# A change to a kernel

A Trainium2 kernel in raw Bass. Each change is traced through the code before it is run; then its result is given, and at the end why.

## The inputs

The reference program's inputs, by name, type and shape:

~~~text
L0_attn_x: float32 [8, 256, 512]
L0_attn_Wq: float32 [512, 512]
L0_attn_Wk: float32 [512, 128]
L0_attn_Wv: float32 [512, 128]
L0_attn_Wo: float32 [512, 512]
L0_ffn_W_base: float32 [512, 512]
L0_ffn_b_base: float32 [512]
L0_ffn_W_router: float32 [8, 512]
L0_ffn_b_router: float32 [8]
L0_ffn_lora_A: float32 [8, 512, 16]
L0_ffn_lora_B: float32 [8, 16, 512]
L1_attn_wq: float32 [512, 4096]
L1_attn_wk: float32 [512, 1024]
L1_attn_wv: float32 [512, 1024]
L1_attn_wo: float32 [4096, 512]
L1_ffn_W1: float32 [512, 2048]
L1_ffn_fc1_bias: float32 [2048]
L1_ffn_W2: float32 [2048, 512]
L1_ffn_fc2_bias: float32 [512]
~~~

## The kernel

This version passes the check below. Parts that the changes do not touch are left out, as marked.

~~~python
import numpy as np
import concourse.bass as bass
from concourse import mybir
from contextlib import ExitStack
F32 = mybir.dt.float32
F32R = mybir.dt.float32r
ALU = mybir.AluOpType
ACT = mybir.ActivationFunctionType
AX = mybir.AxisListType
P = 128
D = 512
KT = D // P
B, S = 8, 256
TT = S // P
# ... lines 15 to 17 left out
def product(pe, out, w, x, first=True, last=True):
    pe.matmul(out, w[0], x[0], start=first, stop=False)
    pe.matmul(out, w[0], x[1], start=False, stop=False)
    return pe.matmul(out, w[1], x[0], start=False, stop=last)
# ... lines 22 to 28 stand in the diff
    SCALE = 0.25
    VC = 32
    with ExitStack() as ctx:
        def sb(name, shape, dt=F32):
            return ctx.enter_context(nc.sbuf_tensor("l0_" + name, shape, dt))
        def sem(name):
            return ctx.enter_context(nc.semaphore("l0_" + name))
        def pair(name, shape):
            return sb(name + "_hi", shape, F32R), sb(name + "_lo", shape, F32R)
        raw = stage[:].bitcast(F32).rearrange("p (k c) -> p k c", k=KT)
        AFTER = 2 * KT * P
        x2T = tuple(stage[:, AFTER + i * KT * S:AFTER + (i + 1) * KT * S].rearrange("p (k t) -> p k t", k=KT) for i in range(2))
        Wqkv, Wo, Wb, Lb = (pair("Wqkv", [P, KT, QW + 2 * KW]), pair("Wo", [P, KT, D]), pair("Wb", [P, KT, D]), pair("Lb", [P, D]))
        Lr = sb("Lr", [P, KT, P + E])
        b_base, b_router, invk = sb("b_base", [P, D]), sb("b_router", [P, E]), sb("invk", [P, E])
        cos, sin = sb("cos", [P, TT, HD]), sb("sin", [P, TT, HD])
        ident_r, mhalf = sb("ident_r", [P, P], F32R), sb("mhalf", [P, 1])
# ... lines 46 to 52 stand in the diff
        V = sb("V", [P, TT, G, VC])
        gate = sb("gate", [P, 3])
        p, nmax = sb("p", [P, 2, 2, 3 * P]), sb("nmax", [P, 2, 4])
        pT = sb("pT", [P, 2, 2, 3 * P])
        ot, rinv, Oat = sb("ot", [P, S]), sb("rinv", [P, TT, 4]), sb("Oat", [P, TT, H, HD])
        OT, x1T32, x1T = pair("OT", [P, KT, S]), sb("x1T32", [P, KT, S]), pair("x1T", [P, KT, S])
        stats, mv = sb("stats", [P, TT, 6]), sb("mv", [P, TT, 2])
        veps, rstd = sb("veps", [P, TT]), sb("rstd", [P, TT])
        z, c0, c1, c2, tau = sb("z", [P, TT, E]), sb("c0", [P, TT, 12]), sb("c1", [P, TT, 12]), sb("c2", [P, TT, 12]), sb("tau", [P, TT])
        c3, hw, hwT = sb("c3", [P, TT, E]), sb("hw", [P, TT, P]), pair("hwT", [P, S])
        bank = ctx.enter_context(nc.psum_tensor("l0_bank", [P, 8, D], F32))
        SB, TB, OB, F0, F1, F2 = 0, 2, 4, 5, 6, 7
        QB = {(0, 0): F2, (1, 0): F0, (0, 1): F0, (1, 1): F0, (2, 0): F0, (2, 1): F2, (3, 0): F0, (3, 1): F1}
        KB = {(0, 0): F2, (0, 1): F2, (1, 0): F2, (1, 1): F1}
        QI = {kt: i for i, kt in enumerate(QB)}
        dve_zeroed, consts_in, xt_in, x_in, raw_in, zeroed = (
            sem("dve_zeroed"), sem("consts_in"), sem("xt_in"), sem("x_in"), sem("raw_in"), sem("zeroed"))
        w_hi, w_lo, ident_set, xs_hi, xs_lo, q_done = (
            sem("w_hi"), sem("w_lo"), sem("ident_set"), sem("xs_hi"), sem("xs_lo"), sem("q_done"))
        kv_done, q_parts, k_parts, v_staged, q_rot, k_rot = (
            sem("kv_done"), sem("q_parts"), sem("k_parts"), sem("v_staged"), sem("q_rot"), sem("k_rot"))
        q_hi, q_lo, k_hi, k_lo, q_turned, k_turned = (
            sem("q_hi"), sem("q_lo"), sem("k_hi"), sem("k_lo"), sem("q_turned"), sem("k_turned"))
        qt_done, k_set, v_set, s_done, masked = (
            sem("qt_done"), sem("k_set"), sem("v_set"), sem("s_done"), sem("masked"))
        exp_done, p_turned, pT_done, pv_done, ot_done = (
            sem("exp_done"), sem("p_turned"), sem("pT_done"), sem("pv_done"), sem("ot_done"))
        o_turned, rinv_done, o_out, oT_turned, oT_hi, oT_lo = (
            sem("o_turned"), sem("rinv_done"), sem("o_out"), sem("oT_turned"), sem("oT_hi"), sem("oT_lo"))
        r_done, added, stats_done, aggr_done, veps_done, rstd_done = (
            sem("r_done"), sem("added"), sem("stats_done"), sem("aggr_done"), sem("veps_done"), sem("rstd_done"))
        normed, x1_turned, x1_32, x1_hi, x1_lo, b_added = (
            sem("normed"), sem("x1_turned"), sem("x1_32"), sem("x1_hi"), sem("x1_lo"), sem("b_added"))
        lr_done, routing_steps, hw_done, hw_turned, hwT_hi, hwT_lo = (
            sem("lr_done"), sem("routing_steps"), sem("hw_done"), sem("hw_turned"), sem("hwT_hi"), sem("hwT_lo"))
# ... lines 88 to 93 stand in the diff
            if isinstance(value, int):
                if total is not None:
                    value = min(value, total)
                if value <= 0:
                    return
            eng.wait_ge(semaphore, value)
        def tok(t):
            return slice(t * P, (t + 1) * P)
        def kt_view(ap):
            return ap.rearrange("p (k t) -> p k t", k=KT)
        def stackers(eng):
            def stack_queries(n, t):
                wait(eng, q_parts, 2 * n + 1 + t)
                wait(eng, q_turned, 8 * n)
# ... lines 108 to 112 left out
                eng.tensor_tensor(Qs[t][:, :, 1], rq[:].unsqueeze(2).to_broadcast([P, H, 2, HD]), Qs[t][:, :, 0].bitcast(F32),
                                   ALU.subtract).then_inc(q_lo, 1)
            def stack_keys(n):
                wait(eng, k_parts, n + 1)
                wait(eng, k_turned, 4 * n)
                for t in range(TT):
                    eng.tensor_tensor(Ks[t][:, :, :, 0], rk[:, t].unsqueeze(2).to_broadcast([P, G, 4, HD]),
                                       tk[:, t].unsqueeze(2).to_broadcast([P, G, 4, HD]), ALU.add).then_inc(k_hi, 1)
# ... lines 121 to 123 left out
                for t in range(TT):
                    ins = eng.tensor_tensor(Ks[t][:, :, :, 1], rk[:, t].unsqueeze(2).to_broadcast([P, G, 4, HD]),
                                             Ks[t][:, :, :, 0].bitcast(F32), ALU.subtract)
                ins.then_inc(k_lo, 1)
            return stack_queries, stack_keys
        @block.sync
        def _(sp):
# ... lines 131 to 142 left out
            for i, (src, n) in enumerate(((w_o, D), (w_base, D))):
                sp.wait_ge(w_lo, KT + i)
                sp.dma_start(raw[:, :, 0:n], src).then_inc(raw_in, 16)
            sp.wait_ge(w_lo, KT + 2)
            sp.dma_start(raw[:, 0, 0:D], w_lb).then_inc(raw_in, 16)
            def batch(m, load_x, load_xt):
# ... lines 149 to 151 left out
                for t in range(TT):
                    sp.wait_ge(normed, 4 * m + 3 + t)
                    sp.dma_start(x2[:, m, t], X[:, t]).then_inc(x2_stored, 16)
# ... lines 155 to 182 left out
        def _(pe):
# ... lines 184 to 356 left out
            def batch(b, heads, tails):
                m, n, first = b - 1, b + 1, isinstance(b, int) and b == 0
# ... lines 359 to 460 left out
            def prologue(n):
# ... lines 462 to 471 left out
                turn_queries(n, 0, 1)
                turn_queries(n, 1, 1)
# ... lines 474 to 487 stand in the diff
                base(m, 1, 0)
                base(m, 0, 1)
                turn_weighted(m)
# ... lines 491 to 496 stand in the diff
            wait(pe, ident_set, 1)
            prologue(0)
# ... lines 499 to 509 left out
        def _(act):
            def split_x(n):
                wait(act, xt_in, 16 * n + 16)
                wait(act, q_done, 2 * n)
                wait(act, kv_done, n)
                act.activation(xT[0][:], xT32[:], ACT.Copy).then_inc(xs_hi, 1)
            def stage_values(n):
                wait(act, kv_done, n + 1)
                wait(act, v_set, n)
                v = bank[:, F1, :].rearrange("p (t c) -> p t c", t=TT)[:, :, KW:]
                act.activation(v32[:].rearrange("p t g d -> p t (g d)"), v, ACT.Copy).then_inc(v_staged, 1)
            def set_values(n):
                wait(act, v_staged, n + 1)
                wait(act, pv_done, NP * n)
                act.activation(V[:, :, :, 0:HD], v32[:], ACT.Copy).then_inc(v_set, 1)
            def queries_turned(n, k, t):
                wait(act, q_turned, 8 * n + QI[k, t] + 1)
                wait(act, s_done, NP * n - NP + 4 * k + 4 if not (isinstance(n, int) and n == 0) else 0)
                act.activation(QT[:, 4 * k:4 * k + 4, tok(t)], bank[:, QB[k, t], :].rearrange("p (j t) -> p j t", j=4), ACT.Copy).then_inc(qt_done, 1)
            def keys_turned(n, k, t):
                wait(act, k_turned, 4 * n + 2 * k + t + 1)
                wait(act, s_done, NP * n - NP + 8 * k + 8 if not (isinstance(n, int) and n == 0) else 0)
                act.activation(KT2[:, 4 * k:4 * k + 4, tok(t)], bank[:, KB[k, t], :].rearrange("p (j t) -> p j t", j=4),
                               ACT.Copy).then_inc(k_set, 1)
            def exponentials(n, i):
                N, st = NP * n + i, i % 2
                for j in range(4):
                    h = j // 2
                    wait(act, masked, 4 * N + j + 1)
                    t = p[:, st, h, 0:2 * P] if j % 2 == 0 else p[:, st, h, 2 * P:]
                    act.activation(t, t, ACT.Exp, bias=nmax[:, st, j:j + 1], scale=-1.0).then_inc(exp_done, 1)
            def turned(n, i):
# ... lines 542 to 544 left out
                act.activation(pT[:, st], bank[:, TB:TB + 2, 0:3 * P], ACT.Copy).then_inc(pT_done, 1)
            def group(n, g):
                wait(act, pv_done, NP * n + 2 * g + 2)
                wait(act, o_turned, G * n + g)
                act.activation(ot[:], bank[:, OB, 0:S], ACT.Copy).then_inc(ot_done, 1)
            def high(dst, sem_in, value, sem_out, b, t, free):
# ... lines 551 to 553 left out
                act.activation(dst[:, :, tok(t)], kt_view(bank[:, b, :]), ACT.Copy).then_inc(sem_out, 1)
# ... lines 555 to 558 left out
            def weighted(m):
                wait(act, hw_turned, m + 1)
                wait(act, z_done, 2 * m)
                act.activation(hwT[0][:], bank[:, F0, 0:S], ACT.Copy).then_inc(hwT_hi, 1)
            def x2_high(m, t):
                high(x2T[0], x2_turned, 2 * m + 1 + t, x2_hi, (F1, F2)[t], t, [(x2T_stored, 32 * m), (w_lo, KT + 3)])
            def outputs_high(m, t):
                high(OT[0], oT_turned, 2 * m + 1 + t, oT_hi, F2, t, [(r_done, 2 * m)])
            def split_next(n):
                if not (isinstance(n, int) and n + 1 >= B):
                    split_x(n + 1)
            def split_late(i):
# ... lines 571 to 576 stand in the diff
                    if i + 1 < NP:
                        exponentials(b, i + 1)
                    elif heads:
                        exponentials(n, i + 1 - NP)
# ... lines 581 to 585 left out
                    if i == 0 and not first:
# ... lines 587 to 637 left out
                    if i == 12:
                        if first:
                            split_late(2)
                    if i == 14:
# ... lines 642 to 647 stand in the diff
                        if tails:
                            x2_high(m, 0)
                            x2_high(m, 1)
# ... lines 651 to 673 left out
            for kt in range(KT):
                wait(act, qkv_in[kt], 16)
                act.activation(Wqkv[0][:, kt], raw[:, kt], ACT.Copy).then_inc(w_hi, 1)
                if kt == 0:
                    wait(act, consts_in, 16 * 3)
                    act.activation(ident_r[:], ident[:], ACT.Copy).then_inc(ident_set, 1)
# ... lines 680 to 690 left out
        def _(dve):
            def rotate_queries(n, t):
                wait(dve, q_done, 2 * n + 1 + t)
# ... lines 694 to 697 left out
                dve.tensor_tensor(tq[:, :, HP:], x[:, :, 0:HP], sin[:, t, HP:].unsqueeze(1).to_broadcast([P, H, HP]), ALU.mult).then_inc(q_parts, 1)
            def rotate_keys(n):
                wait(dve, kv_done, n + 1)
# ... lines 701 to 759 left out
            def sparsemax(m):
# ... lines 761 to 769 left out
                for t in range(TT):
                    ins = dve.max(out=c0[:, t, 4:12], in_=z[:, t])
# ... lines 772 to 796 left out
            def batch(b, heads, tails):
                m, n, first = b - 1, b + 1, isinstance(b, int) and b == 0
# ... lines 799 to 895 left out
            for k, t in enumerate((c0, c1, c2)):
                ins = dve.memset(t[:], 0.0)
            ins = dve.memset(tau[:], 0.0)
            ins.then_inc(dve_zeroed, 1)
            wait(dve, xs_hi, 1)
            dve.tensor_tensor(xT[1][:], xT32[:], xT[0][:].bitcast(F32), ALU.subtract).then_inc(xs_lo, 1)
            for kt in range(KT):
                wait(dve, w_hi, kt + 1)
                dve.tensor_tensor(Wqkv[1][:, kt], raw[:, kt], Wqkv[0][:, kt].bitcast(F32), ALU.subtract).then_inc(w_lo, 1)
# ... lines 905 to 920 left out
        def _(pool):
            def split_x(n):
                wait(pool, xs_hi, n + 1)
                pool.tensor_tensor(xT[1][:], xT32[:], xT[0][:].bitcast(F32), ALU.subtract).then_inc(xs_lo, 1)
# ... lines 925 to 929 left out
            def x1_low(m, t):
# ... lines 931 to 933 left out
                pool.tensor_tensor(x1T[1][:, :, tok(t)], x1T32[:, :, tok(t)], x1T[0][:, :, tok(t)].bitcast(F32), ALU.subtract).then_inc(x1_lo, 1)
# ... lines 935 to 938 left out
            def split_next(n):
                if not (isinstance(n, int) and n + 1 >= B):
                    split_x(n + 1)
            def split_late(i):
                dst, src, hi = ((Wo[1][:], raw[:, :, 0:D], Wo[0][:]), (Wb[1][:], raw[:, :, 0:D], Wb[0][:]),
# ... lines 944 to 949 stand in the diff
                    if i == 0:
                        if heads:
# ... lines 952 to 969 left out
                    if i == 11:
# ... lines 971 to 977 left out
                        if first:
                            split_late(2)
# ... lines 980 to 985 stand in the diff
                    if i == 15:
                        if tails:
# ... lines 988 to 1003 left out
            pool.memset(V[:, :, :, HD:HD + 1], 1.0).then_inc(zeroed, 1)
# ... lines 1005 to 1009 left out
            with pool.Fori(2, B - 2) as b:
                batch(b, True, True)
# ... lines 1012 to 1018 stand in the diff
    KV, QO = 2 * KT * HD, KT * HG * HD
    with ExitStack() as ctx:
        def sb(name, shape, dt=F32):
            return ctx.enter_context(nc.sbuf_tensor("a1_" + name, shape, dt))
        def sem(name):
            return ctx.enter_context(nc.semaphore("a1_" + name))
        def pair(name, shape):
# ... lines 1026 to 1033 stand in the diff
        p = rows_t[:, HG * S:HG * S + 3 * HG * P].rearrange("p (h t) -> p h t", h=HG)
        pT = pair("pT", [P, 3 * HG * P])
        o = pair("o", [P, HG, S])
        stats, mv = sb("stats", [P, TT, 6]), sb("mv", [P, TT, 2])
        veps, rstd, mhalf, gates = sb("veps", [P, TT]), sb("rstd", [P, TT]), sb("mhalf", [P, TT]), sb("gates", [P, 2])
        nmax, rsum, rinv = sb("nmax", [P, 2 * HG]), sb("rsum", [P, 2 * HG]), sb("rinv", [P, 2 * HG])
        bank = ctx.enter_context(nc.psum_tensor("a1_bank", [P, 8, D], F32))
        Q0, KVB, S0, SQ0, Y0 = 0, 2, 3, 5, 6
        ffn_in, xt_in = sem("ffn_in"), [sem(f"xt_in{i}") for i in range(4)]
        y_in, raw_in = sem("y_in"), sem("raw_in")
        w_hi, wkv_lo, wq0_lo, wq1_lo, wo_lo = sem("w_hi"), sem("wkv_lo"), sem("wq0_lo"), sem("wq1_lo"), sem("wo_lo")
        kv_done, q_done, v_turned = sem("kv_done"), sem("q_done"), sem("v_turned")
        s_done, p_turned, o_done, y_done = sem("s_done"), sem("p_turned"), sem("o_done"), sem("y_done")
        vT_copied, v_hi, k_hi, q_hi = sem("vT_copied"), sem("v_hi"), sem("k_hi"), sem("q_hi")
        exp_done, pT_hi, o_hi = sem("exp_done"), sem("pT_hi"), sem("o_hi")
        v_lo, masked, rinv_done, p_ready = sem("v_lo"), sem("masked"), sem("rinv_done"), sem("p_ready")
        k_parts, q_parts, pT_lo, o_lo, y_added = sem("k_parts"), sem("q_parts"), sem("pT_lo"), sem("o_lo"), sem("y_added")
        stats_done, aggr_done, veps_done, rstd_done, normed, mhalf_set = (
            sem("stats_done"), sem("aggr_done"), sem("veps_done"), sem("rstd_done"), sem("normed"), sem("mhalf_set"))
        k_rot, q_rot, k_lo, q_lo = sem("k_rot"), sem("q_rot"), sem("k_lo"), sem("q_lo")
        block = ctx.enter_context(nc.Block())
        wa = w_attn
        kv_parts = ((Wk, slice(0, KT), 0, KV // 2), (Wv, slice(0, KT), KV // 2, KV))
        q_parts_of = ((Wq, slice(0, KT // 2), KV, KV + QO // 2), (Wq, slice(KT // 2, KT), KV + QO // 2, KV + QO))
        o_part = (Wo, slice(0, HG), 0, QO)
        def flat(half, part):
# ... lines 1060 to 1067 stand in the diff
        def rotate_queries(eng, n, i):
            hs = slice(2 * i, 2 * i + 2)
            eng.wait_ge(q_parts, 2 * n + 1 + i)
            eng.tensor_tensor(q32[:, hs, :], q32[:, hs, :], tmp[:, hs, :], ALU.add).then_inc(q_rot, 1)
            eng.wait_ge(q_hi, 2 * n + 1 + i)
            eng.tensor_tensor(q[1][:, hs, :], q32[:, hs, :], q[0][:, hs, :].bitcast(F32), ALU.subtract).then_inc(q_lo, 1)
        @block.sync
        def _(sp):
            sp.wait_ge(x2T_stored, 32 * B)
            for b in range(1, B):
# ... lines 1078 to 1084 stand in the diff
            sp.dma_start(raw1[:], w_ffn[:, 0, 0:raw1.shape[1]]).then_inc(ffn_in, 16)
            sp.dma_start(b2[:], b2_row.partition_broadcast(P)).then_inc(ffn_in, 16)
# ... lines 1087 to 1114 stand in the diff
                    for kt in range(KT):
                        mm = product(pe, bank[:, Q0 + h // 2, h % 2 * S:(h % 2 + 1) * S],
                                     halves(Wq, slice(None), kt, slice(h * HD, (h + 1) * HD)), xT(kt),
                                     kt == 0, kt == KT - 1)
                    if h % 2:
                        mm.then_inc(q_done, 1)
            def scores(m):
# ... lines 1122 to 1128 left out
                first = isinstance(m, int) and m == 0
# ... lines 1130 to 1150 left out
            def rows(m, g):
# ... lines 1152 to 1161 left out
            def values(m, last=False):
                pe.wait_ge(v_lo, m + 1)
# ... lines 1164 to 1170 left out
                for i in range(2):
                    out = bank[:, Q0 + i, :].rearrange("p (h s) -> p h s", h=2)[:, :, P:S]
                    x = halves(pT, slice(None), slice(1024 + i * 256, 1024 + i * 256 + 256))
                    x = tuple(a.rearrange("p (h s) -> p h s", h=2) for a in x)
                    mm = product(pe, out, halves(V, slice(None), 1), x, False, True)
                    mm.then_inc(o_done, 1)
            def step(n, b, g, g_rows):
                scores(n - 1)
                project(n, b, g)
                turn(n - 1)
# ... lines 1181 to 1187 stand in the diff
            step(2, 2, 0, 0)
            pe.wait_ge(xt_in[3], 32 * (B - 3))
            with pe.Fori(3, B) as b:
# ... lines 1191 to 1197 left out
            rows(STEPS - 2, G - 1)
            turn(STEPS - 1)
            values(STEPS - 1, last=True)
            rows(STEPS - 1, G - 1)
        @block.scalar
# ... lines 1203 to 1217 stand in the diff
                act.wait_ge(raw_in, 32 * g + 16)
                if not first:
                    act.wait_ge(y_done, 2 * B * g)
                high_half(o_part, g).then_inc(w_hi, 1)
            def outputs(m):
                for i in range(2):
                    act.wait_ge(o_done, 2 * m + 1 + i)
                    if i == 0 and not (isinstance(m, int) and m == 0):
                        act.wait_ge(y_done, 2 * m)
                    act.activation(o[0][:, 2 * i:2 * i + 2, :], bank[:, Q0 + i, :].rearrange("p (h s) -> p h s", h=2),
                                   ACT.Copy).then_inc(o_hi, 1)
            def softmax(m):
                act.wait_ge(v_turned, m + 1)
                if not (isinstance(m, int) and m == 0):
                    act.wait_ge(o_done, 2 * m)
                act.activation(V[0][:], bank[:, KVB, 0:S].rearrange("p (t d) -> p t d", t=TT), ACT.Copy).then_inc(v_hi, 1)
                for j in range(2 * HG):
                    act.wait_ge(masked, 8 * m + j + 1)
                    h = j % HG
                    t = p[:, h, 2 * P:3 * P] if j < HG else p[:, h, 0:2 * P]
# ... lines 1238 to 1244 stand in the diff
                act.activation(k[0][:], k32[:], ACT.Copy).then_inc(k_hi, 1)
            def queries(n, i):
                act.wait_ge(q_rot, 2 * n + 1 + i)
                act.activation(q[0][:, 2 * i:2 * i + 2, :], q32[:, 2 * i:2 * i + 2, :], ACT.Copy).then_inc(q_hi, 1)
            def turned(m):
                for i in range(3):
                    act.wait_ge(p_turned, 3 * m + 1 + i)
                    if i == 0 and not (isinstance(m, int) and m == 0):
                        act.wait_ge(o_done, 2 * m)
                    act.activation(pT[0][:, i * D:(i + 1) * D], bank[:, S0 + i, :], ACT.Copy).then_inc(pT_hi, 1)
            def step(n):
                if not isinstance(n, int) or n >= 2:
# ... lines 1257 to 1260 left out
                if isinstance(n, int) and n == 1:
                    turned(n - 1)
                    queries(n, 0)
                else:
# ... lines 1265 to 1271 stand in the diff
            step(2)
            with act.Fori(3, B) as b:
                step(b)
            with act.Fori(1, G) as g:
                split_qkv(g)
# ... lines 1277 to 1282 left out
            softmax(STEPS - 1)
            turned(STEPS - 1)
            outputs(STEPS - 1)
# ... lines 1286 to 1292 stand in the diff
                dst = o[1][:, 2 * i:2 * i + 2, :]
                dve.tensor_tensor(dst, bank[:, Q0 + i, :].rearrange("p (h s) -> p h s", h=2),
                                  o[0][:, 2 * i:2 * i + 2, :].bitcast(F32), ALU.subtract).then_inc(o_lo, 1)
            def scored(m, outputs_of=None):
                if outputs_of is not None:
                    outputs(outputs_of, 0)
                if not (isinstance(m, int) and m == 0):
# ... lines 1300 to 1302 left out
                dve.tensor_tensor(V[1][:], bank[:, KVB, 0:S].rearrange("p (t d) -> p t d", t=TT),
                                  V[0][:].bitcast(F32), ALU.subtract).then_inc(v_lo, 1)
                for j in range(2 * HG):
# ... lines 1306 to 1314 left out
                    dve.tensor_tensor_reduce(t, src, msk, -SCALE, BIG, ALU.add, ALU.min,
                                             nmax[:, j:j + 1]).then_inc(masked, 1)
            def normalised(m):
                for half in range(2):
                    c = slice(half * HG, half * HG + HG)
                    dve.wait_ge(exp_done, 8 * m + 4 * half + 4)
                    dve.reciprocal(rinv[:, c], rsum[:, c]).then_inc(rinv_done, 1)
                    dve.wait_ge(rinv_done, 2 * m + half + 1)
                    for h in range(HG):
                        t = p[:, h, 0:2 * P] if half else p[:, h, 2 * P:3 * P]
                        dve.tensor_scalar(t, t, rinv[:, half * HG + h:half * HG + h + 1], None, ALU.mult).then_inc(p_ready, 1)
            def rotate(out, tmp_t, src, heads):
                c = cos[:].unsqueeze(1).to_broadcast([P, heads, S])
                s_lo = sin[0:64].unsqueeze(1).to_broadcast([64, heads, S])
                s_hi = sin[64:128].unsqueeze(1).to_broadcast([64, heads, S])
# ... lines 1330 to 1332 left out
            def keys(n):
                dve.wait_ge(vT_copied, n + 1)
                if not isinstance(n, int) or n >= 1:
                    dve.wait_ge(s_done, 3 * n)
# ... lines 1337 to 1343 stand in the diff
                rotate(q32[:, hs, :], tmp[:, hs, :], bank[:, Q0 + i, :].rearrange("p (h s) -> p h s", h=2), 2)\
                    .then_inc(q_parts, 1)
            def turned(m):
                for i in range(3):
                    dve.wait_ge(pT_hi, 3 * m + 1 + i)
                    c = slice(i * D, (i + 1) * D)
                    dve.tensor_tensor(pT[1][:, c], bank[:, S0 + i, :], pT[0][:, c].bitcast(F32), ALU.subtract).then_inc(pT_lo, 1)
# ... lines 1351 to 1357 left out
            def statistics(b):
                dve.wait_ge(y_added, 2 * ((G - 1) * B + b) + 2)
                gate(gates[:, 0:1])
                for tt in range(TT):
                    dve.bn_stats(stats[:, tt, :], Y[:, TT * b + tt, :]).then_inc(stats_done, 1)
# ... lines 1363 to 1368 left out
            def normalise(b):
                dve.wait_ge(rstd_done, b + 1)
                for tt in range(TT):
                    y = Y[:, TT * b + tt, :]
                    dve.tensor_scalar(y, y, mv[:, tt, 0:1], rstd[:, tt:tt + 1], ALU.subtract, ALU.mult).then_inc(normed, 1)
            def step(n, b_rows, split=None, complete=None):
                scored(n - 1, None if isinstance(n, int) and n < 2 else n - 2)
# ... lines 1376 to 1381 left out
                turned(n - 1)
                if not isinstance(n, int) or n >= 2:
# ... lines 1384 to 1394 stand in the diff
            step(1, None)
            dve.wait_ge(y_in, 16)
# ... lines 1397 to 1421 left out
        def _(pool):
            def step(n):
                pool.wait_ge(k_parts, n + 1)
                pool.tensor_tensor(k32[:], k32[:], tmp[:, HG, :], ALU.add).then_inc(k_rot, 1)
                pool.wait_ge(k_hi, n + 1)
                pool.tensor_tensor(k[1][:], k32[:], k[0][:].bitcast(F32), ALU.subtract).then_inc(k_lo, 1)
# ... lines 1428 to 1445 stand in the diff
                with pool.Fori(2, B) as b:
                    step(g * B + b)
# ... lines 1448 to 1454 left out
            split_qkv(G - 1)
# ... lines 1456 to 1459 left out
            pool.wait_ge(mhalf_set, 1)
            with pool.Fori(3, B) as b:
                step((G - 1) * B + b)
                rescale(b - 3)
            rescale(B - 3)
def ffn1(nc, w_ffn, ident, raw1, b2, out, Y):
    G, FT, C = 8, 2, 4
    CT = NT // C
    CB = B // C
    STEPS = G * C
    W1N, W2N = KT * FT * P, FT * D
    with ExitStack() as ctx:
        def sb(name, shape, dt=F32):
            return ctx.enter_context(nc.sbuf_tensor("f1_" + name, shape, dt))
        def sem(name):
            return ctx.enter_context(nc.semaphore("f1_" + name))
        def pair(name, shape):
            return sb(name + "_hi", shape, F32R), sb(name + "_lo", shape, F32R)
        XT, raw2 = pair("XT", [P, B, KT, S]), sb("raw2", [P, W2N])
        W1, W2, b1 = pair("W1", [P, KT, FT * P]), pair("W2", [P, FT, D]), sb("b1", [P, FT])
        h32, hs = sb("h32", [P, FT, D]), (pair("h0", [P, FT, D]), pair("h1", [P, FT, D]))
        stats, mv, mhalf = sb("stats", [P, CT, 6]), sb("mv", [P, CT, 2]), sb("mhalf", [P, CT])
        veps, rstd = sb("veps", [P, CT]), sb("rstd", [P, CT])
        nmean, shift = sb("nmean", [P, CT]), sb("shift", [P, CT])
        mv3, veps3, rstd3 = sb("mv3", [P, CT, 2]), sb("veps3", [P, CT]), sb("rstd3", [P, CT])
        bank = ctx.enter_context(nc.psum_tensor("f1_bank", [P, 8, D], F32))
        H0, Y0, X0 = 0, 2, 6
        raw1_in, raw2_in = sem("raw1_in"), sem("raw2_in")
        mhalf_set, b1_set, w1_hi, w1_lo, w2_hi, w2_lo = sem("mhalf_set"), sem("b1_set"), sem("w1_hi"), sem("w1_lo"), sem("w2_hi"), sem("w2_lo")
        stats_done, aggr_done, veps_done, rstd_done, normed = (
            sem("stats_done"), sem("aggr_done"), sem("veps_done"), sem("rstd_done"), sem("normed"))
        mean_negated, shift_set, act_normed = sem("mean_negated"), sem("shift_set"), sem("act_normed")
        x_turned, x_hi, x_lo, b2_added = sem("x_turned"), sem("x_hi"), sem("x_lo"), sem("b2_added")
        h_done, gelu_done, h_hi, h_lo = sem("h_done"), sem("gelu_done"), sem("h_hi"), sem("h_lo")
        y_done, y_added, stored = sem("y_done"), sem("y_added"), sem("stored")
        def x_bank(i):
            return Y0 + i % CT if i < 2 * CT and i % CT >= 2 else X0 + i % 2
        def tiles(c, half=None):
            return range(CT * c, CT * c + CT) if half is None else range(CT * c + 2 * half, CT * c + 2 * half + 2)
        block = ctx.enter_context(nc.Block())
        @block.sync
        def _(sp):
            sp.dma_start(raw2[:], w_ffn[:, 0, W1N + FT:]).then_inc(raw2_in, 16)
            with sp.Fori(1, G) as g:
                sp.wait_ge(w1_lo, g)
                sp.wait_ge(b1_set, g)
                sp.dma_start(raw1[:], w_ffn[:, g, 0:W1N + FT]).then_inc(raw1_in, 16)
                sp.wait_ge(w2_lo, g)
                sp.dma_start(raw2[:], w_ffn[:, g, W1N + FT:]).then_inc(raw2_in, 16)
            for i in range(NT):
# ... lines 1510 to 1514 left out
                sp.dma_start(out[:, i, :], Y[:, i, :]).then_inc(stored, 16)
            sp.wait_ge(stored, 16 * NT)
        @block.tensor
        def _(pe):
# ... lines 1519 to 1542 left out
            def rows(s, c, g):
# ... lines 1544 to 1565 left out
        def _(act):
# ... lines 1567 to 1624 left out
        def _(dve):
# ... lines 1626 to 1704 left out
        def _(pool):
            def split(pair_w, raw, size, hi, lo, g):
                pool.wait_ge(hi, g + 1)
                pool.tensor_tensor(pair_w[1][:].rearrange("p a b -> p (a b)"), raw[:, 0:size],
                                   pair_w[0][:].rearrange("p a b -> p (a b)").bitcast(F32), ALU.subtract).then_inc(lo, 1)
# ... lines 1710 to 1712 left out
            def add_b2(n):
                for j in range(CT):
                    i = CT * n + j
                    pool.wait_ge(x_turned, i + 1)
                    pool.tensor_tensor(Y[:, i, :], Y[:, i, :], b2[:], ALU.add).then_inc(b2_added, 1)
# ... lines 1718 to 1734 left out
            for pr in range(CT // 2):
                pool.wait_ge(veps_done, C + 1 + pr)
                c = slice(2 * pr, 2 * pr + 2)
                pool.tensor_tensor(rstd3[:, c], veps3[:, c], mhalf[:, c], ALU.pow).then_inc(rstd_done, 1)
def two_layers(nc, ins, out):
    x2 = nc.dram_tensor("x2", [P, B, TT, D], F32, kind="Internal").ap()
    x2T_hi = nc.dram_tensor("x2T_hi", [P, B, KT, S], F32, kind="Internal").ap()
    x2T_lo = nc.dram_tensor("x2T_lo", [P, B, KT, S], F32, kind="Internal").ap()
    with ExitStack() as ctx:
        def sb(name, shape, dt=F32):
            return ctx.enter_context(nc.sbuf_tensor("kept_" + name, shape, dt))
# ... lines 1746 to 1751 stand in the diff
        later = ((stage[:, 0:first].bitcast(F32), ins["w_attn1"][:, 0, 0:first]), (cos1[:], ins["cos1"]), (sin1[:], ins["sin1"]))
        last = ((early[:, 0].bitcast(F32), x2T_hi[:, 0]), (early[:, 1].bitcast(F32), x2T_lo[:, 0]),
# ... lines 1754 to 1763 stand in the diff
    from concourse.bass_utils import run_bass_kernel_spmd
    a = {name: np.asarray(v) for name, v in inputs.items()}
    def by_contraction(w):
        return w.reshape(KT, P, -1).transpose(1, 0, 2)
# ... lines 1768 to 1784 left out
    sin1 = np.sin(angle1).T.copy()
    sin1[:P // 2] *= -1
    mask = np.zeros((P, S), np.float32)
# ... lines 1788 to 1815 left out
    ins = {name: nc.dram_tensor(name, v.shape, F32, kind="ExternalInput").ap() for name, v in arrays.items()}
# ... lines 1817 to 1820 left out
~~~

## The check

Each version is built for the chip and then run in the instruction-level simulator with its race detector on. The run must end, and the outputs must be finite and agree with the reference within bounds. A version can fail by a data race, a semaphore race, a deadlock, NaN or inf, wrong values, a read of memory that it has not written, or a refusal by the build. The simulator fills memory that was never written with NaN and refuses most reads of bytes that still belong to an earlier tile.

## Change 1, to the kernel above

~~~diff
--- before.py
+++ after.py
@@ -22,7 +22,7 @@
 def halves(pair, *index):
     return tuple(t[index] for t in pair)
 def layer0(nc, xT_in, x_in_t, w_qkv, w_o, w_base, w_lr, w_lb, b_base_row, b_router_row, cos_t, sin_t, mask_t, ident_t,
-           inv_k, x2, x2T_hi, x2T_lo, stage, mask, ident, later, early, rows, last, x2T_stored):
+           inv_k, x2, x2T_hi, x2T_lo, stage, mask, ident, later, early, rows, last, x2T_stored, Wk1, Wv1, Wq1):
     H, G, HD, E, R = 32, 8, 16, 8, 16
     HP, NP = HD // 2, H // 2
     QW, KW = H * HD, G * HD
@@ -46,7 +46,7 @@
         xT32, xT, X = rows[:, 0:KT * S].rearrange("p (k t) -> p k t", k=KT), pair("xT", [P, KT, S]), sb("X", [P, TT, D])
         rq, tq = (rows[:, KT * S + i * H * HD:KT * S + (i + 1) * H * HD].rearrange("p (h d) -> p h d", h=H) for i in range(2))
         rk, tk, v32 = sb("rk", [P, TT, G, HD]), sb("tk", [P, TT, G, HD]), sb("v32", [P, TT, G, HD])
-        Qs = tuple(sb(f"Qs{t}", [P, H, 2, 2, HD], F32R) for t in range(TT))
+        Qs = tuple(Wq1[t][:].rearrange("p k (h a c d) -> p (k h) a c d", a=2, c=2, d=HD) for t in range(TT))
         Ks = tuple(early[:, t].rearrange("p k t -> p (k t)").rearrange("p (g a c d) -> p g a c d", g=G, a=4, c=2) for t in range(TT))
         QT = sb("QT", [P, NP, S], F32R)
         KT2 = sb("KT2", [P, G, S], F32R)
@@ -88,6 +88,7 @@
         z_done, x2_turned, x2_hi, x2_lo, x2_stored = (
             sem("z_done"), sem("x2_turned"), sem("x2_hi"), sem("x2_lo"), sem("x2_stored"))
         later_in, last_in, tables_in, qkv_in = sem("later_in"), sem("last_in"), sem("tables_in"), [sem(f"qkv_in{kt}") for kt in range(KT)]
+        kv1_hi, kv1_lo, q1_hi, q1_lo = sem("kv1_hi"), sem("kv1_lo"), sem("q1_hi"), sem("q1_lo")
         gate_passed, variance_gate, sorting_gate = sem("gate_passed"), sem("variance_gate"), sem("sorting_gate")
         block = ctx.enter_context(nc.Block())
         def wait(eng, semaphore, value, total=None):
@@ -474,14 +475,26 @@
                 turn_queries(n, 2, 0)
                 turn_queries(n, 2, 1)
                 turn_queries(n, 3, 0)
+            def project_next(w, c, out):
+                for kt in range(KT):
+                    product(pe, out, halves(w, slice(None), kt, tok(c)), (early[:, 0, kt], early[:, 1, kt]), kt == 0, kt == KT - 1)
             def epilogue(m):
                 turn_outputs(m, 0)
+                wait(pe, last_in, 16 * len(last))
+                wait(pe, kv1_lo, 1)
+                wait(pe, pT_done, NP * B)
+                project_next(Wk1, 0, bank[:, 2, 0:S])
                 turn_outputs(m, 1)
+                project_next(Wv1, 0, bank[:, 2, S:])
                 attention_rows(m, 0, 0)
                 attention_rows(m, 0, 1)
                 attention_rows(m, 1, 0)
                 attention_rows(m, 1, 1)
+                wait(pe, masked, 4 * NP * B)
+                wait(pe, q1_lo, 2)
+                project_next(Wq1, 0, bank[:, 0, 0:S])
                 turn_x1(m, 0)
+                project_next(Wq1, 1, bank[:, 0, S:])
                 turn_x1(m, 1)
                 lora_down(m)
                 base(m, 0, 0)
@@ -491,6 +504,8 @@
                 base(m, 1, 1)
                 lora_up(m, 0)
                 lora_up(m, 1)
+                project_next(Wq1, 2, bank[:, 1, 0:S])
+                project_next(Wq1, 3, bank[:, 1, S:])
                 turn_x2(m, 0)
                 turn_x2(m, 1)
             wait(pe, consts_in, 16 * 3)
@@ -571,6 +586,16 @@
                 dst, src = ((Wo[0][:], raw[:, :, 0:D]), (Wb[0][:], raw[:, :, 0:D]), (Lb[0][:], raw[:, 0, 0:D]))[i]
                 wait(act, raw_in, 16 * i + 16)
                 act.activation(dst, src, ACT.Copy).then_inc(w_hi, 1)
+            def split_next_keys():
+                wait(act, later_in, 16 * len(later))
+                for i, w in enumerate((Wk1, Wv1)):
+                    ins = act.activation(w[0][:].rearrange("p k c -> p (k c)"), later[0][0][:, i * KT * P:(i + 1) * KT * P], ACT.Copy)
+                ins.then_inc(kv1_hi, 1)
+            def split_next_queries(i):
+                wait(act, last_in, 16 * len(last))
+                wait(act, q_turned, 8 * B)
+                act.activation(Wq1[0][:, 2 * i:2 * i + 2], last[2][0].rearrange("p (k c) -> p k c", k=KT)[:, 2 * i:2 * i + 2],
+                               ACT.Copy).then_inc(q1_hi, 1)
             def batch(b, heads, tails):
                 m, n, first = b - 1, b + 1, isinstance(b, int) and b == 0
                 for i in range(NP):
@@ -642,6 +667,10 @@
                         if heads:
                             queries_turned(n, 2, 0)
                             queries_turned(n, 2, 1)
+                    if i == 4 and not heads:
+                        split_next_keys()
+                    if i in (7, 10) and not heads:
+                        split_next_queries((7, 10).index(i))
                     if i == 15:
                         if heads:
                             queries_turned(n, 3, 0)
@@ -944,6 +973,16 @@
                                 (Lb[1][:], raw[:, 0, 0:D], Lb[0][:]))[i]
                 wait(pool, w_hi, KT + i + 1)
                 pool.tensor_tensor(dst, src, hi.bitcast(F32), ALU.subtract).then_inc(w_lo, 1)
+            def split_next_keys():
+                wait(pool, kv1_hi, 1)
+                for i, w in enumerate((Wk1, Wv1)):
+                    ins = pool.tensor_tensor(w[1][:].rearrange("p k c -> p (k c)"), later[0][0][:, i * KT * P:(i + 1) * KT * P],
+                                             w[0][:].rearrange("p k c -> p (k c)").bitcast(F32), ALU.subtract)
+                ins.then_inc(kv1_lo, 1)
+            def split_next_queries(i):
+                wait(pool, q1_hi, i + 1)
+                pool.tensor_tensor(Wq1[1][:, 2 * i:2 * i + 2], last[2][0].rearrange("p (k c) -> p k c", k=KT)[:, 2 * i:2 * i + 2],
+                                   Wq1[0][:, 2 * i:2 * i + 2].bitcast(F32), ALU.subtract).then_inc(q1_lo, 1)
             def batch(b, heads, tails):
                 m, n, first = b - 1, b + 1, isinstance(b, int) and b == 0
                 for i in range(NP):
@@ -980,6 +1019,10 @@
                     if i == 12:
                         if heads:
                             split_next(n)
+                    if i == 5 and not heads:
+                        split_next_keys()
+                    if i in (11, 12) and not heads:
+                        split_next_queries(i - 11)
                     if i == 14:
                         if tails:
                             rescale(m, 1, 0)
@@ -1012,7 +1055,7 @@
             batch(B - 2, True, True)
             batch(B - 1, False, True)
             epilogue(B - 1)
-def attention1(nc, x2, x2T_hi, x2T_lo, w_attn, w_ffn, b2_row, cos, sin, mask, ident, stage, early, rows_t, raw1, b2, Y, x2T_stored):
+def attention1(nc, x2, x2T_hi, x2T_lo, w_attn, w_ffn, b2_row, cos, sin, mask, ident, stage, early, rows_t, raw1, b2, Y, x2T_stored, Wk, Wv, Wq):
     G, HG, HD = 8, 4, 128
     STEPS = G * B
     SCALE = float(np.float32(1.0 / np.sqrt(HD)))
@@ -1026,8 +1069,7 @@
             return sb(name + "_hi", shape, F32R), sb(name + "_lo", shape, F32R)
         raw = stage[:].bitcast(F32)
         XT = pair("XT", [P, B - 1, KT, S])
-        Wk, Wv = pair("Wk", [P, KT, HD]), pair("Wv", [P, KT, HD])
-        Wq, Wo = pair("Wq", [P, KT, HG * HD]), pair("Wo", [P, HG, D])
+        Wo = pair("Wo", [P, HG, D])
         q32, q, tmp = rows_t[:, 0:HG * S].rearrange("p (h t) -> p h t", h=HG), pair("q", [P, HG, S]), sb("tmp", [P, HG + 1, S])
         k32, k = sb("k32", [P, S]), pair("k", [P, S])
         vT, V = sb("vT", [P, S]), pair("V", [P, TT, HD])
@@ -1060,8 +1102,6 @@
             w, kts = part[0], part[1]
             return w[half][:, kts].rearrange("p a b -> p (a b)")
         def staged(part, g):
-            if part in q_parts_of and isinstance(g, int) and g == 0:
-                return rows_t[:, part[2] - KV:part[3] - KV]
             return raw[:, part[2]:part[3]]
         def low_half(eng, part, g):
             return eng.tensor_tensor(flat(1, part), staged(part, g), flat(0, part).bitcast(F32), ALU.subtract)
@@ -1078,7 +1118,6 @@
                 for half, src in zip(XT, (x2T_hi, x2T_lo)):
                     sp.dma_start(half[:, b - 1].bitcast(F32), src[:, b]).then_inc(xt_in[min(b, 3)], 16)
                 if b == 1:
-                    sp.wait_ge(wkv_lo, 1)
                     sp.dma_start(raw[:, 0:QO], wa[:, 0, KV + QO:]).then_inc(raw_in, 16)
                 if b == 2:
                     sp.dma_start(Y[:], x2).then_inc(y_in, 16)
@@ -1087,28 +1126,29 @@
             with sp.Fori(1, G) as g:
                 sp.wait_ge(wo_lo, g)
                 sp.dma_start(raw, wa[:, g, 0:KV + QO]).then_inc(raw_in, 16)
-                sp.wait_ge(wkv_lo, g + 1)
-                sp.wait_ge(wq0_lo, g + 1)
-                sp.wait_ge(wq1_lo, g + 1)
+                sp.wait_ge(wkv_lo, g)
+                sp.wait_ge(wq0_lo, g)
+                sp.wait_ge(wq1_lo, g)
                 sp.dma_start(raw[:, 0:QO], wa[:, g, KV + QO:]).then_inc(raw_in, 16)
             sp.wait_ge(ffn_in, 32)
         @block.tensor
         def _(pe):
             def project(n, b, g):
-                pe.wait_ge(wkv_lo, g + 1)
+                if not isinstance(g, int):
+                    pe.wait_ge(wkv_lo, g)
                 def xT(kt):
                     if isinstance(b, int) and b == 0:
                         return early[:, 0, kt], early[:, 1, kt]
                     return halves(XT, slice(None), b - 1, kt)
-                if not isinstance(n, int) or n >= 1:
-                    pe.wait_ge(v_lo, n)
+                pe.wait_ge(v_lo, n)
                 for i, w in enumerate((Wk, Wv)):
                     for kt in range(KT):
                         mm = product(pe, bank[:, KVB, i * S:(i + 1) * S], halves(w, slice(None), kt), xT(kt),
                                      kt == 0, kt == KT - 1)
                 mm.then_inc(kv_done, 1)
-                pe.wait_ge(wq0_lo, g + 1)
-                pe.wait_ge(wq1_lo, g + 1)
+                if not isinstance(g, int):
+                    pe.wait_ge(wq0_lo, g)
+                    pe.wait_ge(wq1_lo, g)
                 for h in range(HG):
                     if h % 2 == 0 and (not isinstance(n, int) or n >= 2):
                         pe.wait_ge(o_lo, 2 * n - 3 + h // 2)
@@ -1181,7 +1221,6 @@
                 if not isinstance(n, int) or n >= 2:
                     rows(n - 2, g_rows)
                 values(n - 1)
-            project(0, 0, 0)
             pe.wait_ge(xt_in[1], 32)
             step(1, 1, 0, 0)
             pe.wait_ge(xt_in[2], 32)
@@ -1203,15 +1242,13 @@
         def _(act):
             def high_half(part, g):
                 return act.activation(flat(0, part), staged(part, g), ACT.Copy)
-            def split_qkv(g, first=False):
-                if not first:
-                    act.wait_ge(kv_done, B * g)
-                    act.wait_ge(raw_in, 32 * g)
+            def split_qkv(g):
+                act.wait_ge(kv_done, B * g - 1)
+                act.wait_ge(raw_in, 32 * g)
                 for part in kv_parts:
                     ins = high_half(part, g)
                 ins.then_inc(w_hi, 1)
-                if not first:
-                    act.wait_ge(q_done, 2 * B * g)
+                act.wait_ge(q_done, 2 * B * g - 2)
                 for part in q_parts_of:
                     high_half(part, g).then_inc(w_hi, 1)
             def split_wo(g, first=False):
@@ -1238,7 +1275,8 @@
                     act.activation(t, t, ACT.Exp, bias=nmax[:, j:j + 1], scale=-1.0,
                                    accum_out=rsum[:, j:j + 1]).then_inc(exp_done, 1)
             def projected(n):
-                act.wait_ge(kv_done, n + 1)
+                if not isinstance(n, int) or n >= 1:
+                    act.wait_ge(kv_done, n)
                 act.activation(vT[:], bank[:, KVB, S:2 * S], ACT.Copy).then_inc(vT_copied, 1)
             def keys(n):
                 act.wait_ge(k_rot, n + 1)
@@ -1265,7 +1303,6 @@
                     queries(n, 0)
                     turned(n - 1)
                 queries(n, 1)
-            split_qkv(0, first=True)
             projected(0), keys(0), queries(0, 0), queries(0, 1)
             step(1)
             split_wo(0, first=True)
@@ -1286,7 +1323,7 @@
         @block.vector
         def _(dve):
             def split_wq(g):
-                dve.wait_ge(w_hi, 4 * g + 2)
+                dve.wait_ge(w_hi, 4 * g - 1)
                 low_half(dve, q_parts_of[0], g).then_inc(wq0_lo, 1)
             def outputs(m, i):
                 dve.wait_ge(o_hi, 2 * m + 1 + i)
@@ -1337,7 +1374,8 @@
                     dve.wait_ge(k_lo, n)
                 rotate(k32[:].unsqueeze(1), tmp[:, HG:HG + 1, :], bank[:, KVB, 0:S].unsqueeze(1), 1).then_inc(k_parts, 1)
             def queries(n, i):
-                dve.wait_ge(q_done, 2 * n + 1 + i)
+                if not isinstance(n, int) or n >= 1:
+                    dve.wait_ge(q_done, 2 * n - 1 + i)
                 if not isinstance(n, int) or n >= 1:
                     dve.wait_ge(q_lo, 2 * n)
                 hs = slice(2 * i, 2 * i + 2)
@@ -1384,11 +1422,6 @@
                     accumulate(n - 2, b_rows)
                 if split is not None:
                     split_wq(split)
-            dve.wait_ge(w_hi, 1)
-            for part in kv_parts:
-                ins = low_half(dve, part, 0)
-            ins.then_inc(wkv_lo, 1)
-            split_wq(0)
             keys(0), queries(0, 0), queries(0, 1)
             dve.wait_ge(q_lo, 1)
             rotate_queries(dve, 0, 1)
@@ -1428,18 +1461,18 @@
                 for i in range(1 if isinstance(n, int) and n == 0 else 2):
                     rotate_queries(pool, n, i)
             def split_qkv(g):
-                if not isinstance(g, int) or g > 0:
-                    pool.wait_ge(w_hi, 4 * g + 1)
-                    for part in kv_parts:
-                        ins = low_half(pool, part, g)
-                    ins.then_inc(wkv_lo, 1)
-                pool.wait_ge(w_hi, 4 * g + 3)
+                pool.wait_ge(w_hi, 4 * g - 2)
+                for part in kv_parts:
+                    ins = low_half(pool, part, g)
+                ins.then_inc(wkv_lo, 1)
+                pool.wait_ge(w_hi, 4 * g)
                 low_half(pool, q_parts_of[1], g).then_inc(wq1_lo, 1)
             def split_wo(g):
-                pool.wait_ge(w_hi, 4 * g + 4)
+                pool.wait_ge(w_hi, 4 * g + 1)
                 low_half(pool, o_part, g).then_inc(wo_lo, 1)
             def group(g):
-                split_qkv(g)
+                if not isinstance(g, int):
+                    split_qkv(g)
                 step(g * B)
                 step(g * B + 1)
                 split_wo(g)
@@ -1746,6 +1779,7 @@
         stage, mask, ident = sb("stage", [P, 6 * D], F32R), sb("mask", [P, S]), sb("ident", [P, P])
         cos1, sin1 = sb("cos1", [P, S]), sb("sin1", [P, S])
         early = sb("early", [P, 2, KT, S], F32R)
+        Wk1, Wv1, Wq1 = (tuple(sb(f"{name}_{half}", [P, KT, n], F32R) for half in ("hi", "lo")) for name, n in (("Wk1", P), ("Wv1", P), ("Wq1", D)))
         rows = sb("rows", [P, KT * S + 3 * D])
         x2T_stored = ctx.enter_context(nc.semaphore("x2T_stored"))
         first, queries = 2 * KT * P, KT * D
@@ -1754,10 +1788,10 @@
                 (rows[:, 0:queries], ins["w_attn1"][:, 0, first:first + queries]))
         layer0(nc, ins["xT"], ins["x"], ins["w_qkv0"], ins["w_o0"], ins["w_base"], ins["w_lr"], ins["w_lb"], ins["b_base"],
                ins["b_router"], ins["cos0"], ins["sin0"], ins["mask"], ins["ident"], ins["inv_k"], x2, x2T_hi, x2T_lo,
-               stage, mask, ident, later, early, rows, last, x2T_stored)
+               stage, mask, ident, later, early, rows, last, x2T_stored, Wk1, Wv1, Wq1)
         Y, raw1, b2 = sb("Y", [P, NT, D]), sb("raw1", [P, 2 * KT * P + 2]), sb("b2", [P, D])
         attention1(nc, x2.rearrange("p b t d -> p (b t) d"), x2T_hi, x2T_lo, ins["w_attn1"], ins["w_ffn1"], ins["b2"],
-                   cos1, sin1, mask, ident, stage, early, rows, raw1, b2, Y, x2T_stored)
+                   cos1, sin1, mask, ident, stage, early, rows, raw1, b2, Y, x2T_stored, Wk1, Wv1, Wq1)
         ffn1(nc, ins["w_ffn1"], ident, raw1, b2, out.rearrange("b (t p) d -> p (b t) d", p=P), Y)
 def kernel(**inputs):
     import concourse.bacc as bacc
~~~

### Trace

1. The diff, hunk by hunk.
- `layer0` takes Wk1, Wv1, Wq1.
- `Qs` becomes a view of Wq1's two halves.
- Four semaphores are added: kv1_hi/lo, q1_hi/lo.
- PE `epilogue` gains `project_next` into banks 2, 0 and 1.
- ACT and Pool gain `split_next_keys` and `split_next_queries`, called in batch B-1.
- `attention1` drops its own Wk/Wv/Wq, their g = 0 splits and `project(0, 0, 0)`. It shifts the counts on w_hi, wkv_lo, wq0_lo, wq1_lo, kv_done and q_done.
- `two_layers` allocates the weights in the kept context.

2. Does the `Qs` view have the right shape? Wq1[t] is [128, 4, 512] and D = 512 = h·2·2·16, so h = 8 and (k h) = 32 = H. `Qs[t][:, :, 1]` is then [P, 32, 2, 16], the shape of the broadcast rq. `Ks` is already such a view. The shape holds.

3. Does the weight split overwrite live queries? ACT does `wait(act, q_turned, 8 * B)` before writing Wq1[0]. QI has 8 entries per batch, so 8·8 = 64 means every query transpose of batches 0..7 has completed, and those are the last readers of both Qs halves. Pool writes Wq1[1] only after `wait(pool, q1_hi, i + 1)`, which follows that wait. Batch 7's heads run inside batch(6), before ACT reaches i = 7 of batch(7). No overwrite.

4. Sources of the splits. Keys read `later[0][0][:, i*512:(i+1)*512]`, which is stage 0:1024, after `later_in` reaches 16·len(later). That matches KV = 1024, with Wk in 0:512 and Wv in 512:1024. Queries read rows[:, 0:2048] as 4×512 after `last_in`. Each half i covers kt 2i and 2i+1. All operands are SBUF on ACT and Pool, with F32 in and F32R out, so GpSimd touches no PSUM.

5. Can the new waits on `last_in` hang? ACT blocks at i = 7 of batch 7, and PE blocks in the epilogue. If SP issued `last` only after stores that need ACT's later work, such as `x2_high` of batch 6 at i = 15, this would be a cycle. The issuing SP lines (155 to 182) are left out. Its inputs (batch 0's x2T, dead Ks, dead rows) are all available early in batch 7, so nothing printed forces a late issue. This stays an open risk.

6. Handshake cycle between Pool and ACT. Pool i = 5 needs kv1_hi from ACT i = 4. Pool i = 11 and 12 need q1_hi 1 and 2 from ACT i = 7 and 10. PE needs kv1_lo 1 and q1_lo 2 only after batch(B-1). ACT's splits name no Pool semaphore in their waits. No cycle appears in these lines.

7. PSUM handover in layer0. Bank 2 (TB) is read by ACT's pT copy. `pT_done` reaches NP·B = 16·8 = 128 when the last copy is done, and that exact value is waited for. Banks 0 and 1 (SB) are read by the masking operation: `masked` counts 4 per step, so 4·128 = 512, also waited for. Could another epilogue matmul use banks 0 to 3? The same tail functions run in steady state beside scores and transposes that own 0..3, and their printed users take OB, F0, F1 and F2. The bodies are partly left out.

8. Flags. `project_next(Wk1, 0, bank[:, 2, 0:S])` finishes its group before the Wv1 group starts in columns S:. The PSUM page of the Trainium skill states that a starting matmul clears bits over the bank but not data, so the first half survives. The same holds for Wq1 pairs 0/1 and 2/3. tok(c) equals h·128, and columns h%2·S in bank h//2 match the removed `project`.

9. Is the result read before it is complete? attention1's ACT reads `bank[:, KVB, S:2 * S]` with no wait at n = 0, and DVE reads Q0 likewise. The last projections precede `turn_x2` on PE, and matmuls complete in program order. turn_x2's results feed the x2T stores. KVB = 2 and Q0 = 0 are the same columns, since both contexts take all 8 banks. The block boundary orders the layers: the earlier code read `early` and rows across it with no wait.

10. Counts in attention1. w_hi: g = 0 now gives only Wo, value 1, and Pool waits 4·0+1. g = 1: kv gives 2 = 4-2, Wq halves give 3 and 4, Wo gives 5, matching 4g-2, 4g-1, 4g, 4g+1. g = 7: 26, 27, 28, 29.
- wkv_lo, wq0_lo and wq1_lo are g after group g's split. PE waits g, and SP waits g before the second load.
- kv_done after project(n) is n: projected(1) waits 1, and split_qkv(1) waits 7, set by project(7). q_done: queries(1, 0) waits 1, queries(1, 1) waits 2, and split waits 16-2 = 14.
- raw_in is unchanged: 16 from b == 1, then 32g and 32g+16.

11. Removed waits. SP's `wkv_lo, 1` before loading raw[:, 0:QO] guarded the staged keys. Those are now consumed in layer0, with PE having waited kv1_lo. The x2T part of stage is covered by `x2T_stored, 32 * B`. rows 0:2048, overwritten by q32 and p, were consumed before q1_lo 2. `v_lo, n` in project is unconditional, with n at least 1.

12. Space in layer0, in bytes per partition.
- Kept: 12288 + 1024 + 512 + 2048 + 8192 + 10240 + 24576 = 58880.
- Local projections: weight pairs 24576 + 16384 + 16384 + 4096; xT 8192, X 4096, rk/tk/v32 3072, Lr 2176, b_base 2048, cos/sin 256, ident_r 512.
- Local attention: QT 16384, KT2 8192, V 2048, p and pT 12288, ot 1024, Oat 4096, OT 8192, x1T32 4096, x1T 8192, hw and hwT 3072, small ones 648. Local sum 150024.
- Total 208904 against about 212,800: about 3,900 spare, and padding of some twenty small tensors stays below that.

ffn1: kept 97800 plus 106504 and under 1 KiB more fits. attention1 exchanges equal sizes.

13. The forecast is a pass. The riskiest new access is attention1's unwaited read of banks 0 to 2, closed by the block boundary after the PE order in the epilogue. The residual danger is a hang if the unseen SP lines issue `last` late, then a PSUM conflict in the unseen tail code.

Verdict before the run: it passes the check (chance of passing: 75 in 100).

### Result

The version read memory that it had not written, or went out of bounds.

~~~text
RuntimeError: Attempt to read data for psum tensor a1_bank (id: 2) accessed memory that's potentially conflicting with
  - l0_bank (line 63, 
~~~

## Why change 1 failed

Another version passed the same check. Against the failing version (the hunks that bear on the fault; 4 others are left out):

~~~diff
--- before.py
+++ after.py
@@ -60,7 +60,6 @@
         veps, rstd = sb("veps", [P, TT]), sb("rstd", [P, TT])
         z, c0, c1, c2, tau = sb("z", [P, TT, E]), sb("c0", [P, TT, 12]), sb("c1", [P, TT, 12]), sb("c2", [P, TT, 12]), sb("tau", [P, TT])
         c3, hw, hwT = sb("c3", [P, TT, E]), sb("hw", [P, TT, P]), pair("hwT", [P, S])
-        bank = ctx.enter_context(nc.psum_tensor("l0_bank", [P, 8, D], F32))
         SB, TB, OB, F0, F1, F2 = 0, 2, 4, 5, 6, 7
         QB = {(0, 0): F2, (1, 0): F0, (0, 1): F0, (1, 1): F0, (2, 0): F0, (2, 1): F2, (3, 0): F0, (3, 1): F1}
         KB = {(0, 0): F2, (0, 1): F2, (1, 0): F2, (1, 1): F1}
@@ -1079,7 +1078,6 @@
         stats, mv = sb("stats", [P, TT, 6]), sb("mv", [P, TT, 2])
         veps, rstd, mhalf, gates = sb("veps", [P, TT]), sb("rstd", [P, TT]), sb("mhalf", [P, TT]), sb("gates", [P, 2])
         nmax, rsum, rinv = sb("nmax", [P, 2 * HG]), sb("rsum", [P, 2 * HG]), sb("rinv", [P, 2 * HG])
-        bank = ctx.enter_context(nc.psum_tensor("a1_bank", [P, 8, D], F32))
         Q0, KVB, S0, SQ0, Y0 = 0, 2, 3, 5, 6
         ffn_in, xt_in = sem("ffn_in"), [sem(f"xt_in{i}") for i in range(4)]
         y_in, raw_in = sem("y_in"), sem("raw_in")
@@ -1779,6 +1776,7 @@
         stage, mask, ident = sb("stage", [P, 6 * D], F32R), sb("mask", [P, S]), sb("ident", [P, P])
         cos1, sin1 = sb("cos1", [P, S]), sb("sin1", [P, S])
         early = sb("early", [P, 2, KT, S], F32R)
+        bank = ctx.enter_context(nc.psum_tensor("bank", [P, 8, D], F32))
         Wk1, Wv1, Wq1 = (tuple(sb(f"{name}_{half}", [P, KT, n], F32R) for half in ("hi", "lo")) for name, n in (("Wk1", P), ("Wv1", P), ("Wq1", D)))
         rows = sb("rows", [P, KT * S + 3 * D])
         x2T_stored = ctx.enter_context(nc.semaphore("x2T_stored"))
@@ -1788,11 +1786,11 @@
                 (rows[:, 0:queries], ins["w_attn1"][:, 0, first:first + queries]))
         layer0(nc, ins["xT"], ins["x"], ins["w_qkv0"], ins["w_o0"], ins["w_base"], ins["w_lr"], ins["w_lb"], ins["b_base"],
                ins["b_router"], ins["cos0"], ins["sin0"], ins["mask"], ins["ident"], ins["inv_k"], x2, x2T_hi, x2T_lo,
-               stage, mask, ident, later, early, rows, last, x2T_stored, Wk1, Wv1, Wq1)
+               stage, mask, ident, later, early, rows, last, x2T_stored, Wk1, Wv1, Wq1, bank)
         Y, raw1, b2 = sb("Y", [P, NT, D]), sb("raw1", [P, 2 * KT * P + 2]), sb("b2", [P, D])
         attention1(nc, x2.rearrange("p b t d -> p (b t) d"), x2T_hi, x2T_lo, ins["w_attn1"], ins["w_ffn1"], ins["b2"],
-                   cos1, sin1, mask, ident, stage, early, rows, raw1, b2, Y, x2T_stored, Wk1, Wv1, Wq1)
-        ffn1(nc, ins["w_ffn1"], ident, raw1, b2, out.rearrange("b (t p) d -> p (b t) d", p=P), Y)
+                   cos1, sin1, mask, ident, stage, early, rows, raw1, b2, Y, x2T_stored, Wk1, Wv1, Wq1, bank)
+        ffn1(nc, ins["w_ffn1"], ident, raw1, b2, out.rearrange("b (t p) d -> p (b t) d", p=P), Y, bank)
 def kernel(**inputs):
     import concourse.bacc as bacc
     from concourse.bass_utils import run_bass_kernel_spmd
~~~

In the failing version the first projections of layer 1 are written under one tensor name and read under another. Layer 0's PE epilogue writes them into `l0_bank`, for example `project_next(Wv1, 0, bank[:, 2, S:])`. `attention1` then enters its own `nc.psum_tensor("a1_bank", [P, 8, D], F32)` and has lost `project(0, 0, 0)`, so nothing writes `a1_bank` before it is read. The first reader is likely ACT's `act.activation(vT[:], bank[:, KVB, S:2 * S], ACT.Copy)`, which has no wait at n = 0; DVE's `keys(0)` waits for its `vT_copied`. The message names only the two tensors.

The rule comes from the check and the message: most reads, through a later tensor, of bytes still held by an earlier one are refused.

The four hunks shown cure this for the checker. One `bank`, opened in `two_layers`, is passed to each layer, so writer and reader share a tensor.

On a chip only the checker's objection seems to remain. 8 · 512 · 4 = 16384 bytes is the whole PSUM partition in the Trainium skill, so both tensors must lie on the same bytes, and the skill says nothing resets PSUM data within a process. A chip run of the failing version: not run.

The trace in hindsight. Step 9 went wrong. It reached the exact read, then closed it with "KVB = 2 and Q0 = 0 are the same columns, since both contexts take all 8 banks". That argues about addresses; the check refuses "most reads of bytes that still belong to an earlier tile". The two printed lines `nc.psum_tensor("l0_bank", ...)` and `nc.psum_tensor("a1_bank", ...)`, each inside its own `ExitStack`, show that the writer's name ends with layer 0.

Step 9's comparison, "the earlier code read `early` and rows across it with no wait", does not carry over: those are allocated once in `two_layers` and passed as arguments, so their name survives. The diff treated Wk1, Wv1 and Wq1 that way and left the bank out.

Step 13 named this access as the riskiest and closed it by order alone. The sums in step 12 and the counts in step 10 hold on recount. The late-`last` worry in step 5 did not occur in the simulator: the passing version keeps those waits.

To carry over. When a change moves a producer into an earlier phase, check that the buffer carrying the result, PSUM included, is one allocation open across both phases; equal addresses and correct order do not satisfy a checker that tracks tensors by name.
